# A change to a kernel

A Trainium2 kernel in raw Bass. Each change is traced through the code before it is run; then its result is given, and at the end why.

## The inputs

From the reference program:

~~~python
kernel_name = 'mk_cond_resid_d4_seqx_r4_8e9143'
~~~

The reference program's inputs, by name, type and shape:

~~~text
x: float32 [16, 256, 256]
itok_B_0_7: int32 [16]
condB_zX: float32 [16]
condB_zY: float32 [16]
condB_zR: float32 [16]
fside_BxSxS_0: float32 [16, 256, 256]
itok_B_18_1004: int32 [16]
itok_B_0_2: int32 [16]
L0_cond_weight: float32 [8, 256, 256]
L0_cond_bias: float32 [8, 256]
L2_cond_Wq: float32 [256, 256]
L2_cond_bq: float32 [256]
L2_cond_Wk: float32 [256, 256]
L2_cond_bk: float32 [256]
L2_cond_Wv: float32 [256, 256]
L2_cond_bv: float32 [256]
L2_cond_Wo: float32 [256, 256]
L2_cond_bo: float32 [256]
L2_cond_b_prev: float32 [1, 1, 256]
L2_cond_b_self: float32 [1, 1, 256]
L3_cond_wi: float32 [5, 256, 1024]
L3_cond_wo: float32 [5, 1024, 256]
L3_cond_swi: float32 [2, 256, 1024]
L3_cond_swo: float32 [2, 1024, 256]
L3_cond_g1: float32 [768, 256]
L3_cond_g2: float32 [256, 3]
~~~

## The kernel

This version passes the check below. Parts that the changes do not touch are left out, as marked.

~~~python
from contextlib import ExitStack
import numpy as np
import concourse.bass as bass
from concourse import mybir
ALU = mybir.AluOpType
ACT = mybir.ActivationFunctionType
F32 = mybir.dt.float32
F32R = mybir.dt.float32r
BF16 = mybir.dt.bfloat16
F16 = mybir.dt.float16
I32 = mybir.dt.int32
AX_X = mybir.AxisListType.X
P = 128
B = 16
S = 256
D = 256
C = D // P
H = 16
DH = D // H
SCALE = 1.0 / DH ** 0.5
HALF = H // 2
F = 1024
FC = F // P
NE = 3
CHOSEN = 2
STEPS = 4
LSTEPS = NE * STEPS
VW = 3 * DH + 1
Q_BANDS = [0, 0, 0, 1, 1, 2]
K_BANDS = [0, 1, 2, 0, 1, 0]
MASK_ROW = len(Q_BANDS) * DH
ROWS_MAX = MASK_ROW + 1
# ... lines 33 to 62 stand in the diff
ACT_FREES = ("E", "m", "q", "ks", "vs")
def family(name):
    if name in FAMILIES:
        return name, 0
    return (name[0], int(name[1:])) if name[0] in FAMILIES and name[1:].isdigit() else (None, 0)
RING = [x for x in PE_BODY if family(x)[0]]
assert len(RING) % 2 == 0 and len(RING) == sum(FAMILIES.values())
# ... lines 70 to 76 stand in the diff
FIRST, LAST = 2, B
def in_turn(i, names):
    for name in names:
        if not isinstance(i, int) or 0 <= i - lag(name) < B:
            yield name, i - lag(name)
NPROB = 3
BEHIND = 2
HI_DVE = (11, 13, 15)
LO_DVE = (1, 3, 5, 7) + HI_DVE
# ... lines 86 to 92 stand in the diff
        return
    eng.wait_ge(sem, value)
def build(nc, x, side, seq_len, subject, label, z, w0, b0, wqkvo, vecs, wi, wo, swi, swo,
          g1, g2, consts, iota, out):
    with ExitStack() as ctx:
        def sb(name, shape, dt=F32):
            return ctx.enter_context(nc.sbuf_tensor(name, shape, dt))
        def bank(name):
            return ctx.enter_context(nc.psum_tensor(name, [P, 512], F32))
        def sem(name):
            return ctx.enter_context(nc.semaphore(name))
        exp_hi = sb("exp_hi", [P, NE, 2 * C * F], F32R)
        exp_lo = sb("exp_lo", [P, NE, 2 * C * F], F32R)
        raw = sb("raw", [P, C * F])
        lin_hi = sb("lin_hi", [P, 4, C * D], F32R)
        lin_lo = sb("lin_lo", [P, 4, C * D], F32R)
        gate1 = sb("gate1", [P, NE * C, D])
        gate2 = sb("gate2", [P, C, 3])
        ident = sb("ident", [P, P])
        ident_half = sb("ident_half", [P, P], BF16)
        head_ones = sb("head_ones", [P, C * H])
        ones = sb("ones", [P, 1])
        lap_mats = sb("lap_mats", [P, C * P], F32R)
        vec = sb("vec", [P, C, NVEC])
# ... lines 117 to 129 left out
        att = sb("att", [P, C, D])
        ak_hi = sb("ak_hi", [P, C, S], F32R)
        ak_lo = sb("ak_lo", [P, C, S], F32R)
# ... lines 133 to 139 left out
        react = sb("react", [P, C, S])
# ... lines 141 to 145 left out
        x2b = sb("x2b", [P, C, S])
# ... lines 147 to 157 left out
        m_parts = sb("m_parts", [P, C, 2, 3 * HALF], BF16)
        m_rest = sb("m_rest", [P, C, HALF])
        max_rows = sb("max_rows", [3 * HALF, S], BF16)
# ... lines 161 to 179 left out
        pv = ctx.enter_context(nc.psum_tensor("pv", [P, C, 512], F32))
        pv_bank = [pv[:, t, :] for t in range(C)]
# ... lines 182 to 197 left out
        raw_in = [sem(f"raw{n}_in") for n in range(STEPS)]
# ... lines 199 to 239 left out
        att_done = sem("att_done")
        half_done = sem("half_done")
        att_turned = sem("att_turned")
        att_hi_done = sem("att_hi_done")
        att_split = sem("att_split")
        wo_done = sem("wo_done")
        shared_hi = sem("shared_hi")
        w_split = sem("w_split")
        chosen_hi = sem("chosen_hi")
        hid_filled = sem("hid_filled")
        hid_hi_done = sem("hid_hi_done")
        hid_split = sem("hid_split")
        step_done = sem("step_done")
        e_out_done = sem("e_out_done")
        gate_done = sem("gate_done")
        gate_relu = sem("gate_relu")
        logits_done = sem("logits_done")
        logits_read = sem("logits_read")
        gate_exp = sem("gate_exp")
        gate_set = sem("gate_set")
        scaled = sem("scaled")
        chosen_added = sem("chosen_added")
        mix_link = sem("mix_link")
# ... lines 263 to 268 stand in the diff
            return front_bank[RING.index(name) % 2]
        def chunked(t):
            return t[:, 0:C * S].rearrange("p (c t) -> p c t", c=C)
        def wait_filled(eng, i, name):
            kind, n = family(name)
            wait(eng, filled[kind], FAMILIES[kind], i, n + 1)
        def wait_freed(eng, i, name):
            kind, n = family(name)
            wait(eng, freed[kind], FAMILIES[kind], i, n + 1)
        def wait_prob_split(eng, i, h):
            if h in LO_DVE:
                wait(eng, prob_split_dve, N_LO_DVE[-1], i, N_LO_DVE[h])
            else:
                wait(eng, prob_split_pool, N_LO_POOL[-1], i, N_LO_POOL[h])
        def chosen_piece(n):
            size, source = C * F // STEPS, raw[:, n % STEPS * C * F // STEPS:(n % STEPS + 1) * C * F // STEPS]
            if n < STEPS:
                at = slice(n * F // STEPS, (n + 1) * F // STEPS)
                hi, lo = (part[:, CHOSEN, 0:C * F].rearrange("p (k f) -> p k f", k=C)[:, :, at] for part in (exp_hi, exp_lo))
                return hi, lo, source.rearrange("p (k f) -> p k f", k=C)
            at = slice(C * F + (n - STEPS) * size, C * F + (n - STEPS + 1) * size)
            return exp_hi[:, CHOSEN, at], exp_lo[:, CHOSEN, at], source
        def shared_piece(n):
# ... lines 292 to 299 left out
        def _(sp):
# ... lines 301 to 311 left out
            def load_wi(kind):
                for n in range(STEPS):
                    sp.dma_start(raw[:, n * C * F // STEPS:(n + 1) * C * F // STEPS].rearrange("p (k f) -> p k f", k=C),
                                 wi[bass.ds(kind, 1), :, n * F // STEPS:(n + 1) * F // STEPS].rearrange("o (k p) f -> p (o k) f", p=P)
                                 ).then_inc(raw_in[n], 16)
            def load_wo(kind, n):
                sp.dma_start(raw[:, n * C * F // STEPS:(n + 1) * C * F // STEPS].rearrange("p (f d) -> p f d", d=D),
                             wo[bass.ds(kind, 1), n * F // STEPS:(n + 1) * F // STEPS, :].rearrange("o (f p) d -> p (o f) d", p=P)
                             ).then_inc(raw_in[n], 16)
            def load_shared(n):
                e, half, (_, at) = n // 4, n % 2, shared_piece(n)
                if n % 4 < 2:
                    sp.dma_start(raw[:, at], swi[e, half * P:(half + 1) * P]).then_inc(shared_in[half], 16)
                else:
                    chunks = F // 2
                    sp.dma_start(raw[:, at].rearrange("p (f d) -> p f d", d=D),
                                 swo[e, half * chunks:(half + 1) * chunks].rearrange("(f p) d -> p f d", p=P)).then_inc(shared_in[half], 16)
# ... lines 329 to 332 left out
            def stage(name, i):
                if name == "load":
# ... lines 335 to 340 left out
                    load_x(i)
                    load_s(i)
                    load_small(i, who)
                elif name == "E15":
                    wait_filled(sp, i, name)
                elif name == "kp":
                    sp.dma_start(k_rows[MASK_ROW:MASK_ROW + 1, :, :],
                                 mask_dram[bass.ds(i, 1), :].unsqueeze(1).to_broadcast([1, H, S])).then_inc(mask_placed, 16)
                    wait(sp, q_split, 1, i, 1)
                    place(q_rows, Q_BANDS, q_parts, 0, q_placed)
                    place(q_rows, Q_BANDS, q_parts, 1, q_placed)
                    place(q_rows, Q_BANDS, q_parts, 2, q_placed)
                    wait(sp, k_part_done, 2 * C, i, 2 * C)
                    place(k_rows, K_BANDS, k_parts, 0, k_placed)
                    place(k_rows, K_BANDS, k_parts, 1, k_placed)
                elif name == "k3":
                    wait(sp, k_split, 1, i, 1)
                    place(k_rows, K_BANDS, k_parts, 2, k_placed)
                elif name in ("m0", "m1"):
                    half = int(name[1])
                    wait_freed(sp, i, name)
                    sp.dma_start(q_rows[ROWS_MAX:ROWS_EXP, half * HALF:(half + 1) * HALF, :], max_rows[:, :]).then_inc(max_placed, 16)
                elif name == "wi_load":
# ... lines 364 to 371 stand in the diff
                elif name == "sum":
                    wait(sp, mixed, 1, i, 1)
                    sp.dma_start(out[bass.ds(i, 1)].rearrange("o (c p) t -> p (o c) t", p=P), e_out[:, CHOSEN, :, :]).then_inc(stored, 16)
            sp.dma_start(subject_sb[:, :], subject).then_inc(choice_in, 16)
            load_x(0)
            sp.wait_ge(choice_in, 16)
            load_w0(chooser(subject_sb, 0, w0.shape[0]))
            load_small(0, chooser(subject_sb, 0, w0.shape[0]))
            load_s(0)
            sp.dma_start(vec[:, :, :], vecs).then_inc(consts_in, 16)
            for n in LIN_ORDER:
                sp.dma_start(raw[:, n * C * D:(n + 1) * C * D].rearrange("p (k f) -> p k f", k=C),
                             wqkvo[n].rearrange("(k p) f -> p k f", p=P)).then_inc(lin_in, 16)
            sp.dma_start(x3T[:, 0, :], consts[:, P:3 * P]).then_inc(consts_in, 16)
            sp.dma_start(ident[:, :], consts[:, 0:P]).then_inc(consts_in, 16)
            sp.dma_start(iota_sb, iota).then_inc(consts_in, 16)
            sp.dma_start(len_sb[:, :], seq_len).then_inc(consts_in, 16)
            sp.dma_start(head_ones[:, :], consts[:, 3 * P:3 * P + C * H]).then_inc(consts_in, 16)
            sp.dma_start(label_sb[:, :], label).then_inc(choice_in, 16)
            sp.wait_ge(mask_set, 1)
            sp.dma_start(mask_dram, mask_rows).then_inc(stored, 16)
            sp.wait_ge(bias_done, 1)
            sp.wait_ge(lin_split, 2)
# ... lines 395 to 397 left out
            sp.dma_start(gate1[:, :, :], g1.rearrange("(k p) f -> p k f", p=P)).then_inc(gate_in, 16)
            sp.dma_start(gate2[:, :, :], g2.rearrange("(k p) f -> p k f", p=P)).then_inc(gate_in, 16)
# ... lines 400 to 402 left out
            for i in range(FIRST):
                for name, seq in in_turn(i, SP_FIRST):
                    if name in SP_BODY:
                        stage(name, seq)
                    if seq == 0 and name in SHARED_AT[1:-1]:
                        n = SHARED_AT.index(name) + 1
                        sp.wait_ge(w_split, n - 1)
# ... lines 410 to 420 left out
            sp.wait_ge(stored, 16 * (B + 1))
        @block.tensor
        def _(pe):
            def product(acc, w_hi, w_lo, a_hi, a_lo, first, last):
                nc.tensor.matmul(acc, w_hi, a_hi, start=first, stop=False)
                nc.tensor.matmul(acc, w_hi, a_lo, start=False, stop=False)
                return nc.tensor.matmul(acc, w_lo, a_hi, start=False, stop=last)
            def linear(n):
                return (lin_hi[:, n, :].rearrange("p (k f) -> p k f", k=C),
                        lin_lo[:, n, :].rearrange("p (k f) -> p k f", k=C))
            def feature_major(psum, w, a_hi, a_lo):
                for c in range(C):
                    for k in range(C):
                        last = product(psum[:, c * S:(c + 1) * S], w[0][:, k, c * P:(c + 1) * P],
                                       w[1][:, k, c * P:(c + 1) * P], a_hi[:, k, :], a_lo[:, k, :], k == 0, k == C - 1)
                return last
            def token_major(psum, w, a_hi, a_lo):
                for t in range(C):
                    for k in range(C):
                        last = product(psum[:, t * D:(t + 1) * D], a_hi[:, k, t * P:(t + 1) * P],
                                       a_lo[:, k, t * P:(t + 1) * P], w[0][:, k, :], w[1][:, k, :], k == 0, k == C - 1)
                return last
# ... lines 443 to 450 stand in the diff
                while True:
                    u -= 2
                    if u < 0:
                        u, turn = u + len(RING), turn - 1
                    seq = turn - lag(RING[u])
                    if not isinstance(seq, int) or 0 <= seq < B:
                        wait_freed(pe, seq, RING[u])
                        break
                    if turn < 0:
                        break
                return front_psum(name)
            def attend(i, h):
                wait_prob_split(pe, i, h)
                if h == 0:
                    wait(pe, v_split, 1, i, 1)
                if h == HALF:
                    wait(pe, pv_freed, 1, i, 1)
                for t in range(C):
                    acc = pv[:, t, (h % HALF) * VW:(h % HALF + 1) * VW]
                    for k in range(C):
                        at = k * S + t * P
                        nc.tensor.matmul(acc, prob_hi[:, h % NPROB, at:at + P], v_cols[:, k, h, :], start=(k == 0), stop=False)
# ... lines 473 to 475 left out
            def front(name, i):
                if name == "pvend":
# ... lines 478 to 481 left out
                if name == "x1":
                    wait(pe, in_split, 3, i, 2)
                    last = feature_major(psum, (p_hi, p_lo), x_hi, x_lo)
                elif name == "ks":
# ... lines 486 to 489 left out
                elif name == "lap":
# ... lines 491 to 495 left out
                elif name == "vs":
                    last = token_major(psum, linear(2), s_hi, s_lo)
                elif name == "kp":
                    wait(pe, x2_split, 1, i, 1)
                    last = feature_major(psum, linear(1), x_hi, x_lo)
                elif name == "vp":
# ... lines 502 to 512 left out
                        wait(pe, k_placed, 16 * 6, i, 16 * 6)
                        wait(pe, mask_placed, 16, i, 16)
                    for t in range(C):
                        last = nc.tensor.matmul(psum[:, t * S:(t + 1) * S], q_rows[0:ROWS_MAX, h, t * P:(t + 1) * P],
                                                k_rows[0:ROWS_MAX, h, :], start=True, stop=True)
                elif name in ("m0", "m1"):
                    half = int(name[1])
                    wait(pe, max_split, 2, i, half + 1)
                    for t in range(C):
                        last = nc.tensor.transpose(psum[0:3 * HALF, :].bitcast(BF16)[:, t * P:(t + 1) * P],
                                                   m_parts[:, t, half, :], ident_half[:, :])
                elif name[0] == "E":
                    h = int(name[1:])
                    if h % HALF == 0:
                        wait(pe, max_placed, 16 * 2, i, 16 * (1 + h // HALF))
                    for k in range(C):
                        last = nc.tensor.matmul(psum[:, k * S:(k + 1) * S], k_rows[0:ROWS_EXP, h, k * P:(k + 1) * P],
                                                q_rows[0:ROWS_EXP, h, :], start=True, stop=True)
                last.then_inc(filled[family(name)[0]], 1)
                if name[0] == "E" and int(name[1:]) >= BEHIND:
                    attend(i, int(name[1:]) - BEHIND)
            def hidden(s, j):
                e = s // STEPS
# ... lines 536 to 543 stand in the diff
                    wait(pe, hid_split, LSTEPS, j, s - 1)
                psum = hid_bank[s % 2]
                for f in range(2):
                    at = (2 * (s % STEPS) + f) * P
                    for k in range(C):
                        last = product(psum[:, f * S:(f + 1) * S], hi[:, k, at:at + P], lo[:, k, at:at + P],
                                       x3_hi[:, k, :], x3_lo[:, k, :], k == 0, k == C - 1)
                last.then_inc(hid_filled, 1)
            def project(s, j):
# ... lines 553 to 558 stand in the diff
                    wait(pe, e_out_done, NE, j, e)
                for f in range(2):
                    n = 2 * (s % STEPS) + f
                    if e == CHOSEN and f == 0:
                        wait(pe, w_split, PARTS, j, SHARED + STEPS + 1 + s % STEPS)
                    for c in range(C):
                        last = product(out_bank[c][:, 0:S], hi[:, n, c * P:(c + 1) * P], lo[:, n, c * P:(c + 1) * P],
                                       hid_hi[:, s % 2, f * S:(f + 1) * S], hid_lo[:, s % 2, f * S:(f + 1) * S],
                                       n == 0, n == FC - 1)
                last.then_inc(step_done, 1)
            def rest(name, j):
# ... lines 570 to 576 stand in the diff
                elif name[0] == "H":
                    hidden(int(name[1:]), j)
                elif name[0] == "P":
                    project(int(name[1:]), j)
                elif name == "gate":
                    wait(pe, gate_terms_done, 1, j, 1)
                    for c in range(C):
                        last = nc.tensor.matmul(out_bank[c][:, S:S + 1], gate_terms[:, c * P:(c + 1) * P], ones[:, :], start=True, stop=True)
                    last.then_inc(gate_done, 1)
                elif name == "logits":
                    wait(pe, gate_relu, 1, j, 1)
                    for c in range(C):
                        last = nc.tensor.matmul(out_bank[0][:, 0:3], gate_h[:, c, :], gate2[:, c, :],
                                                start=(c == 0), stop=(c == C - 1))
                    last.then_inc(logits_done, 1)
            def bias_products():
                pe.wait_ge(lin_in, 64)
                pe.wait_ge(consts_in, 16 * 6)
                for c in range(C):
                    for k in range(C):
                        at = k * D + c * P
                        nc.tensor.matmul(pv_bank[0][:, c:c + 1], raw[:, at:at + P], vec[:, k, B_SELF:B_SELF + 1],
                                         start=(k == 0), stop=(k == C - 1))
                for c in range(C):
                    for k in range(C):
                        at = C * D + k * D + c * P
                        last = nc.tensor.matmul(pv_bank[0][:, 2 + 2 * c:4 + 2 * c], raw[:, at:at + P],
                                                vec[:, k, B_PREV:B_PREV + 2], start=(k == 0), stop=(k == C - 1))
                last.then_inc(bias_done, 1)
            def setup_before(name):
# ... lines 607 to 609 left out
                elif name == "ks":
                    pe.wait_ge(lin_split, 2)
                elif name == "lap":
                    pe.wait_ge(consts_set, 1)
                elif name == "vs":
                    pe.wait_ge(lin_split, 4)
            def stage(name, seq):
                if family(name)[0] or name == "pvend":
                    front(name, seq)
                else:
                    rest(name, seq)
# ... lines 621 to 632 left out
        def _(act):
            def front(name, i):
                if name == "x_parts":
                    wait(act, x_in, 16, i, 16)
                    nc.scalar.activation(x_hi[:, :, :], x_raw[:, :, :], ACT.Copy).then_inc(in_hi, 1)
                elif name == "w_parts":
                    wait(act, w0_in, 16, i, 16)
                    nc.scalar.activation(p_hi[:, :, :], w0_raw[:, :, :], ACT.Copy).then_inc(in_hi, 1)
                elif name == "s_parts":
                    wait(act, s_in, 16, i, 16)
                    nc.scalar.activation(s_hi[:, :, :], s_raw[:, :, :], ACT.Copy).then_inc(in_hi, 1)
                elif name == "react":
                    wait_freed(act, i, "x1")
                    nc.scalar.activation(react[:, :, :], x1T[:, :, :], ACT.Identity, bias=z_mid[:, :], scale=z_neg[:, :]
                                         ).then_inc(react_done, 1)
                elif name == "ks":
                    wait_filled(act, i, name)
                    psum = chunked(front_psum(name))
                    for c in range(C):
                        last = nc.scalar.activation(ksT[:, c, :], psum[:, c, :], ACT.Identity, bias=ebias[:, 1, c:c + 1])
                    last.then_inc(freed["ks"], 1)
                elif name == "q":
                    wait_filled(act, i, name)
                    wait(act, qk_done, 1, i - 1, 1)
                    psum = chunked(front_psum(name))
                    for c in range(C):
                        last = nc.scalar.activation(q_full[:, c, :], psum[:, c, :], ACT.Identity, bias=ebias[:, 0, c:c + 1])
                    last.then_inc(freed["q"], 1)
                elif name == "qa":
                    wait_freed(act, i, "q")
                    nc.scalar.activation(q_parts[0], q_full[:, :, :], ACT.Copy).then_inc(q_part_done, 1)
                elif name == "qb":
                    wait(act, q_rest_done, 1, i, 1)
                    nc.scalar.activation(q_parts[1], q_rest[:, :, :], ACT.Copy).then_inc(q_part_done, 1)
                elif name == "x1_parts":
                    wait_freed(act, i, "x1")
                    nc.scalar.activation(x_hi[:, :, :], x1T[:, :, :], ACT.Copy).then_inc(x1_hi, 1)
                elif name == "x2_parts":
                    wait_freed(act, i, "lap")
                    nc.scalar.activation(x_hi[:, :, :], react[:, :, :], ACT.Copy).then_inc(x2_hi, 1)
                elif name == "kp":
                    wait_filled(act, i, name)
                    psum = chunked(front_psum(name))
                    for c in range(C):
                        nc.scalar.activation(k_parts[0][:, c, :], psum[:, c, :], ACT.Identity, bias=ebias[:, 2, c:c + 1]
                                             ).then_inc(k_part_done, 1)
                elif name == "kq":
                    wait_freed(act, i, "kp")
                    for c in range(C):
                        nc.scalar.activation(k_parts[1][:, c, :], k_rest[:, c, :], ACT.Copy).then_inc(k_part_done, 1)
                elif name == "vs":
# ... lines 684 to 686 left out
                    nc.scalar.activation(v_self[:, :, :], chunked(front_psum(name)), ACT.Copy).then_inc(freed["vs"], 1)
                elif name == "vp":
                    wait_filled(act, i, name)
                    psum = chunked(front_psum(name))
# ... lines 691 to 693 left out
                elif name == "x2b":
                    wait(act, x3_done, 1, i - 1, 1)
                    for c in range(C):
                        last = nc.scalar.activation(x2b[:, c, :], react[:, c, :], ACT.Identity, bias=vec[:, c, BO:BO + 1])
                    last.then_inc(x2b_done, 1)
                elif name in ("m0", "m1"):
                    half = int(name[1])
                    heads = slice(half * HALF, (half + 1) * HALF)
                    wait_filled(act, i, name)
                    wait(act, max_placed, 16 * 2, i, 16 * half)
                    nc.scalar.activation(max_rows[:, :], front_psum(name)[0:3 * HALF, :].bitcast(BF16)[:, 0:S], ACT.Copy).then_inc(freed["m"], 1)
                    wait(act, d_self_done, 2, i, half + 1)
                    nc.scalar.activation(p_self[:, :, heads], d_self[:, :, heads], ACT.Exp, scale=SCALE).then_inc(p_self_done, 1)
                elif name[0] == "E":
# ... lines 708 to 711 left out
                    psum = front_psum(name)
                    last = nc.scalar.activation(prob[:, h % NPROB, :], psum[:, :], ACT.Exp, scale=SCALE)
                    if h not in HI_DVE:
                        if h >= NPROB:
                            wait(act, pv_done, H, i, h - NPROB + 1)
                        last = nc.scalar.activation(prob_hi[:, h % NPROB, :], psum[:, :], ACT.Exp, scale=SCALE)
                    last.then_inc(freed["E"], 1)
            def shared_hi_part(n):
                to, at = shared_piece(n)
                act.wait_ge(shared_in[n % 2], 16 * (n // 2 + 1))
                nc.scalar.activation(exp_hi[:, n // 4, to], raw[:, at], ACT.Copy).then_inc(shared_hi, 1)
            def chosen_hi_part(n, j):
                wait(act, raw_in[n % STEPS], 32, j, 16 * (1 + n // STEPS))
                hi, _, source = chosen_piece(n)
                nc.scalar.activation(hi, source, ACT.Copy).then_inc(chosen_hi, 1)
            def keep_output(e, j):
                wait(act, step_done, LSTEPS, j, (e + 1) * STEPS)
                if e == 0:
                    wait(act, stored, 16, j, 16)
                for c in range(C):
                    last = nc.scalar.activation(e_out[:, e, c, :], out_bank[c][:, 0:S], ACT.Copy)
                last.then_inc(e_out_done, 1)
# ... lines 734 to 743 stand in the diff
                    s = int(name[1:])
                    wait(act, hid_filled, LSTEPS, j, s + 1)
                    if s >= 2:
                        wait(act, step_done, LSTEPS, j, s - 1)
                    nc.scalar.activation(hid_hi[:, s % 2, :], hid_bank[s % 2][:, :], ACT.Relu).then_inc(hid_hi_done, 1)
                elif name[0] == "P" and int(name[1:]) % STEPS == STEPS - 1:
                    keep_output(int(name[1:]) // STEPS, j)
                elif name == "logits":
                    wait(act, logits_read, 1, j, 2)
                    nc.scalar.activation(gate_s[:, 4:7], gate_s[:, 1:4], ACT.Exp).then_inc(gate_exp, 1)
                elif name == "x3_parts":
                    wait(act, x3_done, 1, j, 1)
                    nc.scalar.activation(x3_hi[:, :, :], x3T[:, :, :], ACT.Copy).then_inc(x3_hi_done, 1)
                elif name == "x3_keep":
                    wait(act, x3_done, 1, j, 1)
                    wait(act, chosen_added, 1, j - 1, 1)
                    nc.scalar.activation(x3_kept[:, :, :], x3T[:, :, :], ACT.Copy).then_inc(x3_copied, 1)
                elif name == "sum":
                    wait(act, gate_set, 1, j, 1)
                    for e in (0, 1):
                        n = 9 + (e + 1) % NE
                        nc.scalar.activation(e_out[:, e, :, :], e_out[:, e, :, :], ACT.Copy, scale=gate_s[:, n:n + 1]).then_inc(scaled, 1)
            def stage(name, seq):
                if family(name)[0] or name in ("x_parts", "w_parts", "s_parts", "x1_parts", "x2_parts", "react", "qa", "qb", "kq", "x2b"):
                    front(name, seq)
                else:
                    rest(name, seq)
            for i in range(FIRST):
                for name, seq in in_turn(i, ACT_BODY):
                    if seq == 0 and name == "q":
                        act.wait_ge(consts_set, 4)
                    stage(name, seq)
                    if seq == 0 and name in SHARED_AT:
                        shared_hi_part(SHARED_AT.index(name))
            with act.Fori(FIRST, LAST) as i:
                for name, seq in in_turn(i, ACT_BODY):
                    stage(name, seq)
            for i in range(LAST, B + 2):
                for name, seq in in_turn(i, ACT_BODY):
# ... lines 783 to 789 stand in the diff
                ins.then_inc(link_sems[stretch], 1)
# ... lines 791 to 797 stand in the diff
                if name == "x_parts":
                    wait(dve, small_in, 32, i, 32)
                    nc.vector.tensor_scalar(z_neg[:, :], z_sb[:, 2:3], -1.0, None, ALU.mult)
                    linkf(nc.vector.scalar_tensor_tensor(z_mid[:, :], z_sb[:, 1:2], -2.0, z_sb[:, 2:3], ALU.mult, ALU.add))
                    linkf(nc.vector.scalar_tensor_tensor(z_mid[:, :], z_sb[:, 0:1], -2.0, z_mid[:, :], ALU.mult, ALU.add))
                    nc.vector.tensor_scalar(z_mid[:, :], z_mid[:, :], 1.0, None, ALU.add)
                elif name == "x1":
                    wait_filled(dve, i, name)
                    for c in range(C):
                        last = nc.vector.scalar_tensor_tensor(x1T[:, c, :], psum[:, c, :], b0_sb[:, c:c + 1], x_raw[:, c, :],
                                                              ALU.add, ALU.add)
                    last.then_inc(freed["x1"], 1)
                elif name == "x1_parts":
                    wait(dve, x1_hi, 1, i, 1)
                    rest_of(x1T, x_hi, x_lo).then_inc(x1_split, 1)
                elif name == "react":
                    wait(dve, react_done, 1, i, 1)
                    linkf(nc.vector.tensor_tensor(react[:, :, :], react[:, :, :], x1T[:, :, :], ALU.mult))
                    wait(dve, beside_done, 1, i, 1)
                    linkf(nc.vector.scalar_tensor_tensor(react[:, :, :], beside[:, :, :], z_sb[:, 1:2], react[:, :, :],
                                                         ALU.mult, ALU.add))
                elif name == "lap":
                    wait_filled(dve, i, name)
                    nc.vector.scalar_tensor_tensor(react[:, :, :], psum, z_sb[:, 0:1], react[:, :, :],
                                                   ALU.mult, ALU.add).then_inc(freed["lap"], 1)
                elif name == "x2_parts":
                    wait(dve, x2_hi, 1, i, 1)
                    rest_of(react, x_hi, x_lo).then_inc(x2_split, 1)
# ... lines 826 to 828 left out
                elif name == "kp":
# ... lines 830 to 833 left out
                    last.then_inc(freed["kp"], 1)
                elif name == "k3":
# ... lines 836 to 839 left out
                elif name == "vp":
# ... lines 841 to 847 left out
                    last.then_inc(freed["vp"], 1)
                elif name[0] == "S":
                    h = int(name[1:])
                    wait_filled(dve, i, name)
                    nc.vector.tensor_reduce(s_max[:, :, h:h + 1], psum, AX_X, ALU.max).then_inc(freed["S"], 1)
                    if h % HALF == HALF - 1:
                        half = h // HALF
                        heads = slice(half * HALF, (half + 1) * HALF)
                        own, top = s_self[:, :, heads], s_max[:, :, heads]
                        first, second, third = (m_parts[:, :, half, n * HALF:(n + 1) * HALF] for n in range(3))
                        wait_freed(dve, i, name)
                        nc.vector.scalar_tensor_tensor(top, top, 1.0, own, ALU.mult, ALU.max).then_inc(max_done, 1)
                        wait(dve, max_done, 2, i, half + 1)
# ... lines 861 to 865 left out
                elif name[0] == "E":
                    h = int(name[1:])
                    wait_freed(dve, i, name)
                    if h in HI_DVE:
# ... lines 870 to 873 left out
                elif name == "half":
                    wait(dve, pv_done, H, i, HALF)
                    wait(dve, p_self_done, 2, i, 1)
                    heads = slice(0, HALF)
                    for t in range(C):
                        sums = pv[:, t, 0:HALF * VW].rearrange("p (h w) -> p h w", w=VW)
                        nc.vector.tensor_reduce(att[:, t, 0:HALF * DH].rearrange("p (h d) -> p h d", d=DH),
                                                sums[:, :, 0:3 * DH].rearrange("p h (g d) -> p h d g", g=3), AX_X, ALU.add)
                    sums = pv[:, :, 0:HALF * VW].rearrange("p t (h w) -> p t h w", w=VW)
                    nc.vector.tensor_tensor(den[:, :, heads], sums[:, :, :, 3 * DH], p_self[:, :, heads], ALU.add).then_inc(pv_freed, 1)
                    wait(dve, pv_freed, 1, i, 1)
                    nc.vector.reciprocal(den[:, :, heads], den[:, :, heads]).then_inc(den_done, 1)
                elif name == "att":
                    wait(dve, pv_done, H, i, H)
                    wait(dve, p_self_done, 2, i, 2)
                    wait(dve, own_done, 1, i, 1)
                    heads = slice(HALF, H)
                    sums = pv[:, :, 0:HALF * VW].rearrange("p t (h w) -> p t h w", w=VW)
                    linkf(nc.vector.tensor_tensor(den[:, :, heads], sums[:, :, :, 3 * DH], p_self[:, :, heads], ALU.add))
                    nc.vector.reciprocal(den[:, :, heads], den[:, :, heads])
                    for t in range(C):
                        by_head = att[:, t, HALF * DH:D].rearrange("p (h d) -> p h d", d=DH)
                        linkf(nc.vector.tensor_reduce(by_head, sums[:, t, :, 0:3 * DH].rearrange("p h (g d) -> p h d g", g=3), AX_X, ALU.add))
                    for t in range(C):
                        own = v_self[:, t, HALF * DH:D]
                        linkf(nc.vector.tensor_tensor(att[:, t, HALF * DH:D], att[:, t, HALF * DH:D], own, ALU.add))
                    for t in range(C):
                        by_head = att[:, t, HALF * DH:D].rearrange("p (h d) -> p h d", d=DH)
                        last = nc.vector.tensor_tensor(by_head, by_head, den[:, t, heads].unsqueeze(2).to_broadcast([P, HALF, DH]), ALU.mult)
                    last.then_inc(att_done, 1)
            def rest(name, j):
# ... lines 905 to 914 stand in the diff
                    wait(dve, gate_set, 1, j, 1)
                    y = e_out[:, CHOSEN, :, :]
                    wait(dve, x3_copied, 1, j, 1)
                    nc.vector.scalar_tensor_tensor(y, y, gate_s[:, 9:10], x3_kept[:, :, :], ALU.mult, ALU.add).then_inc(chosen_added, 1)
                elif name == "wo":
                    wait(dve, wo_done, 1, j, 1)
                    wait(dve, x2b_done, 1, j, 1)
                    wait(dve, x3_copied, 1, j, 0)
                    nc.vector.tensor_tensor(x3T[:, :, :], chunked(pv_bank[1]), x2b[:, :, :], ALU.add).then_inc(x3_done, 1)
                elif name == "x3_parts":
                    wait(dve, x3_hi_done, 1, j, 1)
                    nc.vector.tensor_tensor(x3_lo[:, :, :], x3T[:, :, :], x3_hi[:, :, :].bitcast(F32), ALU.subtract).then_inc(x3_split, 1)
                elif name[0] == "H":
                    s = int(name[1:])
                    wait(dve, hid_hi_done, LSTEPS, j, s + 1)
                    nc.vector.scalar_tensor_tensor(hid_lo[:, s % 2, :], hid_bank[s % 2][:, :], 0.0,
                                                   hid_hi[:, s % 2, :].bitcast(F32), ALU.max, ALU.subtract).then_inc(hid_split, 1)
                elif name[:-1] == "gate":
                    e = int(name[-1])
                    wait(dve, e_out_done, NE, j, e + 1)
                    if e == 0:
                        dve.wait_ge(gate_in, 32)
                    for k in range(C):
                        w, y = gate1[:, (e + 1) % NE * C + k, :], e_out[:, e, k, 0:1]
# ... lines 939 to 945 left out
                elif name == "relu":
# ... lines 947 to 950 left out
                elif name == "logits":
# ... lines 952 to 955 left out
                elif name == "mix":
# ... lines 957 to 960 left out
            def turn(i):
                linked.update(dict.fromkeys(LINKS, 0))
                for name, seq in in_turn(i, DVE_BODY):
                    if family(name)[0] or name in ("x_parts", "x1_parts", "x2_parts", "react", "k3", "half", "att"):
                        front(name, seq)
                    else:
                        rest(name, seq)
                    if isinstance(i, int) and i == 0 and name == "x1_parts":
                        setup()
                assert all(n in (0, LINKS[stretch]) for stretch, n in linked.items()), linked
            def setup():
# ... lines 972 to 982 left out
                nc.vector.tensor_copy(ident_half[:, :], ident[:, :]).then_inc(consts_set, 1)
# ... lines 984 to 986 left out
                nc.vector.tensor_tensor(ebias[:, 0, :], pv_bank[0][:, 0:2], vec[:, :, BQ], ALU.add)
                nc.vector.tensor_tensor(ebias[:, 1, :], pv_bank[0][:, 3:6:2], vec[:, :, BK], ALU.add)
                nc.vector.tensor_tensor(ebias[:, 2, :], pv_bank[0][:, 2:6:2], vec[:, :, BK], ALU.add).then_inc(consts_set, 1)
# ... lines 990 to 997 left out
        def _(pool):
            def split_shared(n):
                to, at = shared_piece(n)
                pool.wait_ge(shared_hi, n + 1)
                nc.gpsimd.tensor_tensor(exp_lo[:, n // 4, to], raw[:, at], exp_hi[:, n // 4, to].bitcast(F32),
                                        ALU.subtract).then_inc(w_split, 1)
            def split_chosen(n, j):
                wait(pool, chosen_hi, PARTS, j, n + 1)
                hi, lo, source = chosen_piece(n)
                nc.gpsimd.tensor_tensor(lo, source, hi.bitcast(F32), ALU.subtract).then_inc(w_split, 1)
            def stage(name, i):
                first = isinstance(i, int) and i == 0
                if name[0:2] in ("wi", "wo"):
                    split_chosen(int(name[2]) + STEPS * (name[1] == "o"), i)
                elif name in ("x_parts", "w_parts", "s_parts"):
                    n = ("x_parts", "w_parts", "s_parts").index(name)
# ... lines 1014 to 1016 left out
                elif name == "x1":
                    wait_freed(pool, i, "x1")
# ... lines 1019 to 1021 left out
                elif name == "qa":
                    wait(pool, q_part_done, 2, i, 1)
                    nc.gpsimd.tensor_tensor(q_rest[:, :, :], q_full[:, :, :], q_parts[0], ALU.subtract).then_inc(q_rest_done, 1)
                elif name == "qb":
                    wait(pool, q_part_done, 2, i, 2)
                    nc.gpsimd.tensor_tensor(q_parts[2], q_rest[:, :, :], q_parts[1], ALU.subtract).then_inc(q_split, 1)
                elif name == "ks":
                    wait_freed(pool, i, "ks")
                    nc.gpsimd.tensor_tensor(ksT[:, :, :], ksT[:, :, :], q_full[:, :, :], ALU.mult).then_inc(qk_done, 1)
                elif name == "sum":
                    y = e_out[:, CHOSEN, :, :]
# ... lines 1033 to 1037 left out
                elif name == "vp":
                    wait_freed(pool, i, "vp")
# ... lines 1040 to 1043 left out
                elif name == "m1":
# ... lines 1045 to 1048 left out
                elif name == "norm":
                    cols = slice(0, HALF * DH)
                    wait(pool, den_done, 1, i, 1)
                    wait(pool, own_done, 1, i, 1)
                    nc.gpsimd.tensor_tensor(att[:, :, cols], att[:, :, cols], v_self[:, :, cols], ALU.add).then_inc(norm_link, 1)
                    wait(pool, norm_link, 1, i, 1)
                    for t in range(C):
                        by_head = att[:, t, cols].rearrange("p (h d) -> p h d", d=DH)
                        last = nc.gpsimd.tensor_tensor(by_head, by_head, den[:, t, 0:HALF].unsqueeze(2).to_broadcast([P, HALF, DH]),
# ... lines 1058 to 1080 left out
def kernel(**inputs):
# ... lines 1082 to 1085 left out
    qk_perm = np.array([(C * n + c) * DH + d for c in range(C) for d in range(DH) for n in range(HALF)])
# ... lines 1087 to 1093 left out
    lap = np.zeros((C, P, P), np.float32)
    for m in range(P):
        for c in range(C):
            for k in (C * m + c - 1, C * m + c + 1):
                k = k if 0 <= k < D else 2 * (C * m + c) - k
                lap[c, k // C, m] += 1.0
    ones = np.zeros((P, C, H), np.float32)
    for c in range(C):
        for m in range(P):
            ones[m, c, C * (m % HALF) + c] = 1.0
    consts = np.concatenate([np.eye(P, dtype=np.float32), lap[0], lap[1], ones.reshape(P, C * H)], axis=1)
# ... lines 1105 to 1107 left out
    arrays = {
# ... lines 1109 to 1113 left out
        "wi": a["L3_cond_wi"][:, feat], "wo": a["L3_cond_wo"][:, :, feat], "swi": a["L3_cond_swi"][:, feat],
# ... lines 1115 to 1122 left out
~~~

## The check

Each version is built for the chip and then run in the instruction-level simulator with its race detector on. The run must end, and the outputs must be finite and agree with the reference within bounds. A version can fail by a data race, a semaphore race, a deadlock, NaN or inf, wrong values, a read of memory that it has not written, or a refusal by the build. The simulator fills memory that was never written with NaN and refuses most reads of bytes that still belong to an earlier tile. The race detector takes semaphore waits and drains, with what follows from them, as order. Queue order serves between TensorE's matmuls and transposes, except in the row-tile case below; on another engine it does not order a compute instruction's write after an earlier compute instruction's read, whatever the distance. It also counts as data races, when nothing orders them, two engines on one PSUM bank and 32-partition quadrant, reads included; two matmuls from different row tiles of one tiling mode into one bank and quadrant; and two Pool instructions in which different Q7 cores both read or both write the same 16 partitions, the cores being counted from each operand's start partition. A wait on an engine's compute instruction covers its earlier compute instructions. Most reads of SBUF or PSUM bytes last written under another tensor's name are refused, padding included.

## Change 1, to the kernel above

~~~diff
--- before.py
+++ after.py
@@ -33,30 +33,31 @@
 ROWS_EXP = ROWS_MAX + 3
 MASKED = -1.0e30
 PE_BODY = """
-H0 S0 S1 H1 S2 S3 P0 S4 S5 H2 S6 S7 P1 H3 S8 S9 P2 m0 H4 S10 S11 P3 H5
-E0 S12 E1 P4 E2 S13 H6 E3 S14 P5 E4 S15 H7 E5 P6 E6 m1 H8 E7
-x1 P7 q E8 H9 E9 lap P8 E10 H10 E11 E12 kp E13 P9 E14 H11 E15 P10 ks pvend P11
-vs aT vp wo gate self logits
+S8 S9 P2 m0 H4 S10 S11 P3 H5 E0 S12 P4 E1 S13 H6 E2 S14 P5 E3 S15 H7 E4 P6 E5 E6 m1 H8 E7
+x1 P7 q E8 H9 E9 lap P8 E10 H10 E11 P9 E12 kp E13 H11 E14 E15 P10 ks pvend P11
+vs aT vp wo gate self H0 S0 S1 logits H1 S2 S3 P0 S4 S5 H2 S6 S7 P1 H3
 """.split()
 ACT_BODY = """
-H0 wi0 x3_keep H1 wi1 H2 wi2 wi3 H3 wo0 m0 H4 wo1 x_parts P3 H5 w_parts E0 E1 wo2 E2 H6 E3 wo3 E4 H7 E5 s_parts E6 m1 H8 E7
-x1_parts react q E8 P7 H9 E9 qa E10 x2_parts H10 E11 qb E12 kp E13 kq E14 H11 E15 ks P11
-vs aT vp x3_parts x2b logits sum
+m0 wo0 H4 wo1 x_parts P3 H5 E0 E1 w_parts H6 E2 wo2 E3 H7 wo3 E4 E5 s_parts E6 m1 H8 E7
+x1_parts react q E8 P7 H9 E9 qa E10 x2_parts H10 E11 qb E12 kp E13 kq H11 E14 E15 ks P11
+vs aT vp x3_parts x2b H0 logits wi0 H1 sum wi1 x3_keep H2 wi2 wi3 H3
 """.split()
 DVE_BODY = """
-S0 S1 H0 S2 S3 H1 S4 S5 S6 H2 S7 S8 H3 S9 x_parts S10 H4 S11 S12 H5 E1 S13 gate0 H6 S14 E3 S15 H7 E5 H8 E7
-x1 x1_parts react H9 half lap gate1 x2_parts H10 E11 kp E13 k3 H11 E15
-att aT gate2 vp wo x3_parts relu self logits mix scale
+S8 H3 S9 S10 H4 S11 S12 H5 E1 S13 gate0 H6 S14 E3 S15 H7 x_parts E5 H8 E7
+x1 x1_parts react H9 half lap x2_parts gate1 H10 E11 kp E13 k3 H11 E15
+att aT gate2 vp wo x3_parts relu self S0 S1 logits H0 S2 mix S3 H1 scale S4 S5 S6 H2 S7
 """.split()
 POOL_BODY = """
-wi0 wi1 wi2 wi3 wo0 x_parts wo1 w_parts E0 wo2 E2 wo3 E4 s_parts E6 m1 x1 E8 E9 qa E10 norm qb E12 E14 ks vp sum
+wo0 x_parts wo1 E0 w_parts E2 wo2 E4 wo3 s_parts E6 m1 x1 E8 E9 qa E10 norm qb E12 E14 ks vp wi0 wi1 sum wi2 wi3
 """.split()
 SP_BODY = """
-load wo0 wo1 wo2 wo3 m0 m1 wi_load E15 kp k3 sum
+load m0 m1 wi_load E15 kp k3 wo_load0 wo_load1 wo_load2 wo_load3 sum
 """.split()
 S_OF, E_OF = [f"S{h}" for h in range(H)], [f"E{h}" for h in range(H)]
 PRESENT = "load x_parts w_parts s_parts x1 x1_parts react q qa qb lap x2_parts ks vs kp kq k3 vp x2b self".split()
-PREVIOUS = S_OF + E_OF + "m0 m1 half norm pvend att aT wo x3_parts wi_load".split()
+PRESENT += S_OF[:HALF]
+PREVIOUS = S_OF[HALF:] + E_OF + """m0 m1 half norm pvend att aT wo x3_parts x3_keep H0 H1 H2 H3 P0 P1
+wi_load wi0 wi1 wi2 wi3 wo_load0 wo_load1 wo_load2 wo_load3""".split()
 def lag(name):
     return 0 if name in PRESENT else 1 if name in PREVIOUS else 2
 FAMILIES = {"S": H, "E": H, "m": 2, "x1": 1, "q": 1, "lap": 1, "ks": 1, "vs": 1, "kp": 1, "vp": 1, "self": 1}
@@ -70,7 +71,7 @@
 EARLY = ("x_parts", "x1", "react", "lap")
 SHARED_AT = ["ks", "vp", "E0", "E2", "E4", "E6", "m1", "E8"]
 SHARED = len(SHARED_AT)
-SP_FIRST = "load wo0 wo1 wo2 wo3 m0 E0 E2 E4 E6 m1 wi_load E15 kp k3 vp sum".split()
+SP_FIRST = "load m0 E0 E2 E4 E6 m1 wi_load E15 kp k3 vp wo_load0 wo_load1 wo_load2 wo_load3 sum".split()
 assert [x for x in SP_FIRST if x in SP_BODY] == SP_BODY
 LIN_ORDER = [0, 1, 2, 3]
 PARTS = 2 * STEPS
@@ -86,7 +87,7 @@
 N_LO_DVE = [sum(g in LO_DVE for g in range(h + 1)) for h in range(H)]
 N_LO_POOL = [h + 1 - N_LO_DVE[h] for h in range(H)]
 BQ, BK, BO, BV, B_PREV, B_SELF, NVEC = range(7)
-LINKS = {"early": 4, "attention": 4 + 5 + len(HI_DVE), "rest": 8}
+LINKS = {"early": 4, "maxima0": 2, "maxima1": 2, "attention": 5 + len(HI_DVE), "rest": 8}
 def wait(eng, sem, per_turn, turn, n):
     value = turn * per_turn + n
     if isinstance(value, int) and value <= 0:
@@ -263,6 +264,7 @@
         mixed = sem("mixed")
         stored = sem("stored")
         early_link = sem("early_link")
+        maxima_link = [sem("maxima0_link"), sem("maxima1_link")]
         attention_link = sem("attention_link")
         rest_link = sem("rest_link")
         def front_psum(name):
@@ -364,8 +366,8 @@
                     kind = chooser(label_sb, i, wi.shape[0])
                     wait(sp, w_split, PARTS, i, SHARED)
                     load_wi(kind)
-                elif name[0:2] == "wo":
-                    n = int(name[2])
+                elif name[:-1] == "wo_load":
+                    n = int(name[-1])
                     kind = chooser(label_sb, i, wo.shape[0])
                     wait(sp, w_split, PARTS, i, SHARED + n + 1)
                     load_wo(kind, n)
@@ -443,8 +445,7 @@
             def transposed(psum, src):
                 for c in range(C):
                     for t in range(C):
-                        last = nc.tensor.transpose(psum[:, c * S + t * P:c * S + (t + 1) * P],
-                                                   src[:, t, c * P:(c + 1) * P], ident[:, :])
+                        last = nc.tensor.transpose(psum[:, c, t * P:(t + 1) * P], src[:, t, c * P:(c + 1) * P], ident[:, :])
                 return last
             def open_bank(i, name):
                 u, turn = RING.index(name), i + lag(name)
@@ -536,8 +537,9 @@
                 (hi, _), (lo, _) = expert_w(exp_hi, e), expert_w(exp_lo, e)
                 if s == 0:
                     wait(pe, x3_split, 1, j, 1)
-                    pe.wait_ge(w_split, SHARED)
                     pe.wait_ge(gate_in, 32)
+                if s % STEPS == 0 and e < CHOSEN:
+                    pe.wait_ge(w_split, 4 * e + 2)
                 if e == CHOSEN:
                     wait(pe, w_split, PARTS, j, SHARED + 1 + s % STEPS)
                 if s >= 2:
@@ -553,6 +555,8 @@
                 e = s // STEPS
                 (_, hi), (_, lo) = expert_w(exp_hi, e), expert_w(exp_lo, e)
                 wait(pe, hid_split, LSTEPS, j, s + 1)
+                if s % STEPS == 0 and e < CHOSEN:
+                    pe.wait_ge(w_split, 4 * e + 4)
                 if s == 0:
                     wait(pe, logits_read, 1, j, 1)
                 elif s % STEPS == 0:
@@ -570,7 +574,7 @@
                 if name == "aT":
                     wait(pe, att_done, 1, j, 1)
                     wait(pe, half_done, 1, j, 1)
-                    transposed(pv_bank[0], att).then_inc(att_turned, 1)
+                    transposed(pv, att).then_inc(att_turned, 1)
                 elif name == "wo":
                     wait(pe, att_split, 1, j, 1)
                     feature_major(pv_bank[1], linear(3), ak_hi, ak_lo).then_inc(wo_done, 1)
@@ -734,10 +738,8 @@
             def rest(name, j):
                 if name == "aT":
                     wait(act, att_turned, 1, j, 1)
-                    psum = chunked(pv_bank[0])
-                    for c in range(C):
-                        last = nc.scalar.activation(ak_hi[:, c, :], psum[:, c, :], ACT.Identity, bias=vec[:, c, BV:BV + 1])
-                    last.then_inc(att_hi_done, 1)
+                    for c in range(C):
+                        nc.scalar.activation(ak_hi[:, c, :], pv[:, c, 0:S], ACT.Identity, bias=vec[:, c, BV:BV + 1]).then_inc(att_hi_done, 1)
                 elif name[0:2] in ("wi", "wo"):
                     chosen_hi_part(int(name[2]) + STEPS * (name[1] == "o"), j)
                 elif name[0] == "H":
@@ -783,7 +785,7 @@
                     stage(name, seq)
         @block.vector
         def _(dve):
-            link_sems = {"early": early_link, "attention": attention_link, "rest": rest_link}
+            link_sems = {"early": early_link, "maxima0": maxima_link[0], "maxima1": maxima_link[1], "attention": attention_link, "rest": rest_link}
             linked = dict.fromkeys(LINKS, 0)
             def link(ins, stretch, seq):
                 linked[stretch] += 1
@@ -791,7 +793,7 @@
                 wait(dve, link_sems[stretch], LINKS[stretch], seq, linked[stretch])
             def front(name, i):
                 def linkf(ins):
-                    link(ins, "early" if name in EARLY else "attention", i)
+                    link(ins, "early" if name in EARLY else f"maxima{int(name[1:]) // HALF}" if name[0] == "S" else "attention", i)
                 def rest_of(src, hi, lo):
                     return nc.vector.tensor_tensor(lo[:, :, :], src[:, :, :], hi[:, :, :].bitcast(F32), ALU.subtract)
                 psum = chunked(front_psum(name)) if family(name)[0] else None
@@ -905,10 +907,9 @@
                 def linke(ins):
                     link(ins, "rest", j)
                 if name == "aT":
-                    wait(dve, att_hi_done, 1, j, 1)
-                    psum = chunked(pv_bank[0])
-                    for c in range(C):
-                        last = nc.vector.scalar_tensor_tensor(ak_lo[:, c, :], psum[:, c, :], vec[:, c, BV:BV + 1],
+                    for c in range(C):
+                        wait(dve, att_hi_done, C, j, c + 1)
+                        last = nc.vector.scalar_tensor_tensor(ak_lo[:, c, :], pv[:, c, 0:S], vec[:, c, BV:BV + 1],
                                                               ak_hi[:, c, :].bitcast(F32), ALU.add, ALU.subtract)
                     last.then_inc(att_split, 1)
                 elif name == "scale":
~~~

### Trace

1. The diff in order.
- Bodies: S0–S7 move to the end of the turn with lag 0. H0–H3, P0, P1, x3_keep, wi0–wi3 and the chosen wo loads get lag 1. The SP names become `wo_load0..3`.
- `SP_FIRST` follows the SP body.
- `LINKS`: "attention" loses 4, and "maxima0" and "maxima1" get 2 each, with two new semaphores.
- `transposed` writes `psum[:, c, ...]`, so aT fills both pv banks.
- H and P get staged `w_split` waits.
- ACT aT increments `att_hi_done` per chunk, and DVE aT waits per chunk.

2. Lags and counts. S0–S7 of sample i run in turn i and S8–S15 in turn i+1, before S0 of i+1, so `filled["S"]` counts in sample order. H0–H3 of j run in turn j+1 and H4 in turn j+2, before H0 of j+1, so `hid_filled`, `hid_split` and `step_done` keep their order. In `Fori`, i runs 2..15; lag 2 gives 0..13 and lag 1 gives 1..14. The tail turns 16 and 17 close sample 15.

3. Ring. In order it is S8 S9 m0 S10 S11 E0 S12 E1 S13 E2 S14 E3 S15 E4 E5 E6 m1 E7 x1 q E8 E9 lap E10 E11 E12 kp E13 E14 E15 ks vs vp self S0..S7. That is 42 entries, equal to 16+16+2+8 and even. `open_bank` waits for the entry two back: S8 waits for S6, m0 for S8, S11 for m0, S0 for vp, S1 for self. Wrapping takes turn-1; at i=2 the smallest sequence is 1, so it stays valid.

4. Does the turn end deadlock?
- PE runs self, H0, S0, S1, logits, H1, S2, S3, P0. H0 needs `x3_split`, and DVE gives it before relu. S0 needs the SP placements, which come from `qb`, `kq` and `k3`, all earlier. PE logits needs relu, ahead of DVE S0.
- DVE runs S0 S1 logits H0 S2 mix S3 H1 scale. H0 needs ACT H0, which follows x2b. mix needs `gate_exp` from ACT logits, which needs only DVE logits.
- ACT wi0 H1 sum wi1 x3_keep H2: sum needs `gate_set` (mix), and mix needs S2 filled, which PE gives after H1 without ACT sum. x3_keep needs `chosen_added` from scale, before DVE S4. scale needs `x3_copied` of its own sample, made one turn earlier.
- ACT H2 needs `step_done` for P0; PE P0 needs `hid_split` from DVE H0. PE H2 needs `hid_split` 1 and H3 needs 2. DVE H3 waits in the next turn, ahead of S9; PE P2 needs only H2's split. No cycle.

5. The middle of the turn. DVE half waits for pv_done 8, given by attend(7) after PE E9; attend(8) after E10 waits `pv_freed`. DVE reaches half through H9, and PE H9 precedes E9. PE P9 before E12 needs DVE H9. ACT runs kp E13 kq H11, DVE kp E13 k3 H11, PE kp E13 H11: every need points backwards. On Pool, E4 precedes wo3 while ACT has wo3 before E4, so both are reached.

6. Chosen weights. ACT wi0 of j, in turn j+1, writes `exp_hi[:, CHOSEN]`. Do H8–H11 of j-1 still read it? ACT P11 earlier in that turn waits `step_done` 12, which covers them. Pool's low part follows `chosen_hi`. wo0 of j in turn j+2 falls after P11 of j-1. `raw`: wi_load waits `w_split` for SHARED plus all 8 pieces of j-1, and Pool wo3 of j-1 comes in that turn near E4, before m1. wo_load n waits for wi n. SP sum then needs `mixed`, which comes from Pool sum, before wi2. SP's next-turn load is needed by none of these.

7. Start-up. Pieces 0 and 1 are split at ks and vp in turn 0, and the other six in turn 1 up to E8. H0 of sample 0 is at the end of turn 1 and wants 2; P0 wants 4, H4 6, P4 8. By `shared_piece`'s use, n//4 is the expert and n%4 below 2 is wi, so the thresholds fit. SP wi_load(0) wants 8 and stands ahead of kp(1); E8 of sample 0 does not need kp(1). P0 of sample 0 waits `logits_read` 1, as the old order did before any logits, so the early increment (its line left out) must exist.

8. Do P0 of j and logits of j-1 clash in `out_bank`? PE logits comes first, and P0 waits `logits_read` j+1, given by DVE's read. The gate column is read by relu, which logits waits for.

9. hid buffers. H0 of j+1 writes `hid_bank[0]`, last read for H10; PE P10 waited `hid_split` 11. `hid_hi[0]` was last read by P10, and ACT P11 waited for it. `hid_lo` follows `hid_hi_done`. `x3_hi` is rewritten by x3_parts after ACT P11, so H11 is past. x3T is rewritten by DVE wo, which waits `x3_copied` j, the copy from the turn before.

10. Maxima. S7 and S15 each hold two links in lines left out; the old total 4 was for both halves, so 2 each fits. att has 1+2+2=5 links and HI_DVE 3. Sequence i for S7 and i-1 for S15 now share a turn, hence the separate semaphores, and each advances 2 per sample. `name[0] == "S"` does not catch "self". S7 reads `s_self`, written just before on the same engine: `wait_freed(dve, i, name)` waits for S7's own reduce, a later DVE instruction, so it covers self. `m_rest` is reused across the halves: PE m0 waits `max_split` before S10, so S15 follows S7's read of it. `d_self` half 0 was read by ACT m0, and att waits `p_self_done` before the next S7.

11. aT. The transposes write pv banks 0 and 1, columns 0..255. Their readers are done: `att_done` and `half_done` are waited on. ACT c=0 reads bank 0, then c=1 reads bank 1; DVE c=0 waits `C*j+1` and reads bank 0 while ACT may be in bank 1. The Trainium skill's PSUM page makes two engines collide only on one bank and quadrant, so this is clear. DVE c=1 waits for `C*j+2`. PE wo overwrites bank 1 after `att_split`, behind both reads. Next attend writes to pv follow H0's `x3_split`, which is after DVE wo's read.

12. SP kp overwrites `q_rows` and `k_rows` after E15 of the previous sample, and all its S are earlier on PE. m0's rows lie above `ROWS_MAX`, outside what S8–S15 read.

13. `e_out`: ACT P3 of j waits `stored` for j-1, sent at the end of the previous turn. The gate stages and mix keep lag 2 and their order, so "rest" stays at 8.

14. Weighing. No printed line leaves a race or a cycle. The riskiest new access is aT in pv bank 1, closed by `wait(dve, att_hi_done, C, j, c + 1)` and PE's `wait(pe, att_split, 1, j, 1)`. The remaining doubt is in omitted lines, such as the waits in load. The forecast is a pass.

Verdict before the run: it passes the check (chance of passing: 80 in 100).

### Result

The version deadlocked.

~~~text
DeadlockException: Deadlock detected!
simulate(): machine quiescent with 46 timeline(s) still parked — deadlock:
  core 0 I-155: parked on SemWait { wait: SyncWait { sync_type: semaphore, id: 187, ant_name: Some("w_split"), wait_mode: sem_ge_imm, wait_value: Some(3), wait_reg: None }, receive_overhead_ns: 0 }
  core 0 I-2931: parked on SemWait { wait: SyncWait { sync_type: semaphore, id: 121, ant_name: Some("E_filled"), wait_mode: sem_ge_imm, wait_value: Some(1), wait_reg: None }, receive_overhead_ns: 8 }
  core 0 I-3689: parked on SemWait { wait: SyncWait { sync_type: semaphore, id: 190, ant_name: Some("hid_hi_done"), wait_mode: sem_ge_imm, wait_value: Some(4), wait_reg: None }, receive_overhead_ns: 7 }
[cut]
~~~

## Trying a fix

The printed lines name three waits; the other 43 are cut. `wait_value: 4` on `hid_hi_done` is DVE's `wait(dve, hid_hi_done, LSTEPS, j, s + 1)` for H3 of sample 0. Change 1 gives H3 lag 1 for every engine, but leaves it second in `DVE_BODY`, while H0, H1 and H2 stand at its end. So DVE reaches H3(0) at the head of turn 1, and PE and ACT produce it at that turn's end. `freed["S"]` for S9 then never comes, PE stops in `open_bank` for S10, ACT waits for `E_filled` 1 at E0, and shared piece 2 is never split: SP waits for `w_split` 3 at E2. Step 4 wrongly placed H3 in the next turn. DVE H3 must follow H2 in the same turn; lag 2 would misplace PE's and ACT's H3. The other bodies keep their order.

~~~diff
--- before.py
+++ after.py
@@ -44,7 +44,7 @@
 """.split()
 DVE_BODY = """
-S8 H3 S9 S10 H4 S11 S12 H5 E1 S13 gate0 H6 S14 E3 S15 H7 x_parts E5 H8 E7
+S8 S9 S10 H4 S11 S12 H5 E1 S13 gate0 H6 S14 E3 S15 H7 x_parts E5 H8 E7
 x1 x1_parts react H9 half lap x2_parts gate1 H10 E11 kp E13 k3 H11 E15
-att aT gate2 vp wo x3_parts relu self S0 S1 logits H0 S2 mix S3 H1 scale S4 S5 S6 H2 S7
+att aT gate2 vp wo x3_parts relu self S0 S1 logits H0 S2 mix S3 H1 scale S4 S5 S6 H2 S7 H3
 """.split()
 POOL_BODY = """
~~~

DVE now runs H0 to H3 in order in one turn. Its H3 needs ACT H3, which needs PE H3 and P1; those need only `hid_split` 2 and the frees of earlier S entries, all given before DVE H3. P2 and H4 come later. `hid_lo[1]` stays guarded through `step_done`, and no link count changes. The first fault stopped the run in turn 1, so a race hidden in the later overlap or in left-out waits remains the risk. Chance of passing: 77 in 100.

The patched version passed the check.

The run confirms that DVE's H3 was the fault and that nothing else fails in the simulator; the patched version was not run on a chip. It cures the order and adds no wait, but S8's reduce now stands behind H3. "those need only `hid_split` 2" is short: in queue order P1 follows P0's `pe.wait_ge(w_split, 4 * e + 4)`, and ACT H3 follows `wi3`'s `raw_in` wait.

## Why change 1 failed

The rule comes from the code: `in_turn` runs a name for sample i minus `lag(name)`, the same on all engines, so names of equal lag must keep a workable order inside one turn. Before change 1, H3 had lag 2 on all engines, together with H0 to H2, and preceded S8 on PE, so DVE's H3 between S8 and S9 came after its producers. A chip would hang too: the Trainium skill's PSUM page calls VectorE's queue strict FIFO, and its hang page lists unsatisfiable waits (not run).

The trace in hindsight. Step 4 went wrong: "DVE H3 waits in the next turn, ahead of S9". That assumed DVE's early H3 serves the sample whose H0–H2 ran at the end of the previous turn. Step 2 had already set down "H0–H3 of j run in turn j+1", which contradicts it: with lag 1 the early H3 of turn i belongs to sample i-1, whose H0–H2 stand at the end of that same turn.

Writing out turn 1 with `lag("H3")` = 1 shows the wait standing before any hidden part exists. Step 2's claim that `hid_split` keeps its order is therefore false for DVE, and so are step 4's "No cycle" and step 14's "No printed line leaves a race or a cycle". Step 3 had the bank link that stops PE at S10, the wait for the entry two back, but never joined it to DVE's list. The patched version puts H3 behind H2 and S7.

To carry over. When a change gives a stage another lag or another place in a per-engine list, write out the early turns as (name, sample) pairs for every engine. Then check that nothing the stage's producers on the other engines need, for that same sample, stands behind the stage's own wait.
